# A change to a kernel

A Trainium2 kernel in Tile. Each change is traced through the code before it is run; then its result is given, and at the end why.

## The inputs

From the reference program:

~~~python
kernel_name = 'mk_seq_preln_d2_jaxref_r4_0e266a'
~~~

The reference program's inputs, by name, type and shape:

~~~text
L0_attn_x: float32 [1, 4096, 256]
L0_attn_Wk: float32 [64, 256]
L0_attn_Wv: float32 [64, 256]
L0_attn_Wq: float32 [64, 256]
L0_attn_fast_alpha: float32 []
L0_attn_slow_alpha: float32 []
L0_attn_nm_w1: float32 [128, 64]
L0_attn_nm_b1: float32 [128]
L0_attn_nm_w2: float32 [64, 128]
L0_attn_nm_b2: float32 [64]
L0_attn_ir_w1: float32 [64, 256]
L0_attn_ir_b1: float32 [64]
L0_attn_ir_w2: float32 [1, 64]
L0_attn_ir_b2: float32 [1]
L0_attn_pw: float32 [3, 256]
L0_attn_Wo: float32 [256, 64]
L0_attn_norm_w: float32 [64]
L0_ffn_w_router: float32 [256, 8]
L0_ffn_w1: float32 [8, 256, 1024]
L0_ffn_b1: float32 [8, 1024]
L0_ffn_w2: float32 [8, 1024, 256]
L0_ffn_b2: float32 [8, 256]
L1_attn_time_decay: float32 [256]
L1_attn_time_first: float32 [256]
L1_attn_W_tm: float32 [256, 768]
L1_attn_g1: float32 [256]
L1_attn_b1: float32 [256]
L1_attn_tmk: float32 [1, 1, 256]
L1_attn_tmv: float32 [1, 1, 256]
L1_attn_tmr: float32 [1, 1, 256]
L1_attn_W_cm: float32 [256, 1024]
L1_attn_W_cp: float32 [1024, 256]
L1_attn_g2: float32 [256]
L1_attn_b2: float32 [256]
L1_attn_cmk: float32 [1, 1, 256]
L1_attn_cmr: float32 [1, 1, 256]
L1_ffn_w1_w: float32 [1024, 256]
L1_ffn_w1_s: float32 [1024]
L1_ffn_w2_w: float32 [1024, 256]
L1_ffn_w2_s: float32 [1024]
L1_ffn_h1_w: float32 [1024, 1024]
L1_ffn_h1_s: float32 [1024]
L1_ffn_h2_w: float32 [1024, 1024]
L1_ffn_h2_s: float32 [1024]
L1_ffn_w3_w: float32 [256, 1024]
L1_ffn_w3_s: float32 [256]
~~~

## The kernel

This version passes the check below. Parts that the changes do not touch are left out, as marked.

~~~python
from contextlib import ExitStack
import concourse.bass as bass
import concourse.tile as tile
from concourse import mybir
from concourse.masks import make_identity
from concourse._compat import with_exitstack
F32 = mybir.dt.float32
I32 = mybir.dt.int32
F32R = mybir.dt.float32r
AF = mybir.ActivationFunctionType
ALU = mybir.AluOpType
AX = mybir.AxisListType
P = 128
S = 4096
D = 256
# ... lines 16 to 30 left out
for _name, _w in [
    ("alpha", 2), ("ir_b1", 1), ("ir_b2", 1), ("nm_b1", 1), ("nm_b2", 1), ("norm_w", 1),
    ("b1e", NE * FF // P), ("wd", 2), ("wu", 2), ("g1", 2), ("b1", 2), ("g2", 2), ("b2", 2),
    ("tm", 6), ("cmk", 2), ("cmr", 2), ("s1", 8), ("s2", 8), ("sh1", 8), ("sh2", 8), ("s3", D),
# ... lines 35 to 39 left out
def mk_seq_kernel(ctx: ExitStack, tc: tile.TileContext, a: dict, out: bass.AP):
# ... lines 41 to 69 left out
        o, _ = _COLS[name]
        return vec[:rows, o + i : o + i + 1]
    def cols(name):
        o, w = _COLS[name]
        return vec[:, o : o + w]
# ... lines 75 to 84 left out
    for o, nm in ((0, "WkT"), (DS, "WqT"), (2 * DS, "WvT"), (3 * DS, "pwT")):
# ... lines 86 to 90 left out
    for o, nm in ((0, "WvT"), (DS, "ir_w1T")):
# ... lines 92 to 95 left out
    o, _ = _COLS["ir_b1"]
# ... lines 97 to 112 left out
    def bcast(ap, shape):
        return ap.to_broadcast(shape)
    class Plan:
        def __init__(self, steps=()):
            self.steps = list(steps)
        def at(self, time, rank, step):
            self.steps.append((time, rank, len(self.steps), step))
        def run(self):
            for _, _, _, step in sorted(self.steps, key=lambda s: s[:3]):
                step()
    MIX, OUT, FEED, REST = range(4)
# ... lines 124 to 150 left out
    NF = FF // P
    a1 = ctx_a.enter_context(tc.tile_pool(name="a1", bufs=1))
    a2 = ctx_a.enter_context(tc.tile_pool(name="a2", bufs=2))
    al = cols("alpha")
# ... lines 155 to 164 left out
    with tc.tile_pool(name="pow", bufs=1) as tmp:
# ... lines 166 to 170 left out
        first = tmp.tile([P, P + 1], F32, name="first")
        nc.gpsimd.memset(first, 0.0)
        nc.gpsimd.memset(first[:, 0:1], 1.0)
        for f in range(2):
# ... lines 175 to 187 left out
            nc.vector.tensor_tensor_scan(pw, ab, first, 0.0, ALU.mult, ALU.add)
# ... lines 189 to 195 left out
    before = ac.tile([P, NE, NE], F32, name="before")
# ... lines 197 to 221 left out
    for r in range(2 * NE * S // (8 * P)):
        d, r = (xe_d, ys_d)[r * 8 * P // (NE * S)], r % (NE * S // (8 * P))
        nc.sync.dma_start(
            out=d[r * 8 * P : (r + 1) * 8 * P, :].rearrange("(p r) d -> p r d", r=8),
            in_=bcast(zero.unsqueeze(1), [P, 8, D]),
# ... lines 227 to 258 left out
        base=0, channel_multiplier=-1,
# ... lines 260 to 270 left out
    memory = {"ns": None, "n": 0}
    def moments(b, z, key, i):
# ... lines 273 to 277 left out
    def root(out, x, scale, eps):
        nc.vector.tensor_scalar(out, x, scale, eps, ALU.mult, ALU.add)
# ... lines 280 to 292 left out
    def project(b):
        z = zs[b]
        y = {}
        def mom(i):
            moments(b, y, "ln0", i)
        def roots():
            y["rs"] = a2.tile([P, NT], F32, tag="ln0_rs", name=f"ln0_rs_{b}")
            root(y["rs"], y["mv"][:, :, 1], 1.0, LN_EPS)
        def norm(i):
# ... lines 302 to 304 left out
        def flip(c):
            flipped(y, c, f"xnT_{b}")
        def keep(c):
# ... lines 308 to 359 left out
        def gates():
# ... lines 361 to 364 left out
            nc.vector.tensor_tensor(kd, us, bcast(ndec.unsqueeze(1), [P, NT, 2]), ALU.mult)
# ... lines 366 to 375 left out
        def keys():
            kq = z["KQ"] = KQ[b % 2]
            nc.vector.tensor_tensor(
                kq[:, :, 0, :], y["kq"][:, :, 0, :], bcast(y["rn"][:, :, 0:1], [P, NT, DS]),
                ALU.mult,
            )
        def queries():
            nc.vector.tensor_tensor(
                z["KQ"][:, :, 2:, :], bcast(y["kq"][:, :, 1:2, :], [P, NT, 2, DS]),
                bcast(y["rn"][:, :, 1:2].unsqueeze(3), [P, NT, 2, DS]), ALU.mult,
            )
        def ends():
            z["ke"] = a2.tile([P, NT, 2, DS], F32, tag="ke", name=f"ke_{b}", bufs=3)
            nc.vector.tensor_tensor(
                z["ke"], bcast(z["KQ"][:, :, 0:1, :], [P, NT, 2, DS]),
                bcast(kend.unsqueeze(1).unsqueeze(3), [P, NT, 2, DS]), ALU.mult,
            )
        def starts():
            ly = z["LY"] = a2.tile([P, NT, 2, 2, P], F32, tag="LY0", name=f"LY0_{b}")
            nc.vector.tensor_tensor(
                ly[:, :, :, 1, :DS], bcast(z["KQ"][:, :, 0:1, :], [P, NT, 2, DS]),
                bcast(y["kd"].unsqueeze(3), [P, NT, 2, DS]), ALU.mult,
            )
        def values():
            nc.vector.tensor_tensor(
                z["LY"][:, :, :, 1, DS:], bcast(z["v"].unsqueeze(2), [P, NT, 2, DS]),
                bcast(z["us"].unsqueeze(3), [P, NT, 2, DS]), ALU.mult,
            )
        def logits():
# ... lines 405 to 408 left out
            nc.vector.tensor_tensor(z["pr"], lg, bcast(mx.unsqueeze(2), [P, NT, 3]), ALU.subtract)
        def exps():
            nc.scalar.activation(z["pr"], z["pr"], AF.Exp)
        def shares():
# ... lines 413 to 416 left out
            nc.vector.tensor_tensor(pr, pr, bcast(sm.unsqueeze(2), [P, NT, 3]), ALU.mult)
            z["cr"] = a2.tile([P, NT, 2], F32, tag="cr", name=f"cr_{b}", bufs=4)
            nc.vector.tensor_tensor(
                z["cr"], pr[:, :, 0:2], bcast(al.unsqueeze(1), [P, NT, 2]), ALU.mult
            )
        def overlaps():
# ... lines 423 to 427 left out
            nc.vector.tensor_tensor(
                cw, z["pr"][:, :, 0:2], bcast(oma.unsqueeze(1), [P, NT, 2]), ALU.mult
            )
            nc.vector.tensor_tensor(cw, cw, bcast(qd.unsqueeze(2), [P, NT, 2]), ALU.mult)
        for t, rank, fn in (
            *((-42 + i / 2, REST, lambda i=i: mom(i)) for i in range(NT)), (-40.5, REST, roots),
            *((-38 + i / 2, REST, lambda i=i: norm(i)) for i in range(NT)),
            (-34, MIX, lambda: flip(0)), (-33.5, REST, lambda: keep(0)),
            (-33, MIX, lambda: flip(1)), (-32.5, REST, lambda: keep(1)),
            (-31, MIX, lambda: tokens_(0)), (-30.5, REST, lambda: keep_tokens(0)),
            (-30, MIX, lambda: tokens_(1)), (-29.5, REST, lambda: keep_tokens(1)),
            (-29, MIX, features), (-29, REST, squares), (-28.5, REST, keep_values),
            (-28, REST, gelus), (-27.25, REST, keep_gate),
            (-27.5, REST, norms), (-27, REST, logits), (-25, REST, keys), (-24, REST, queries),
            (-26, MIX, target1), (-25.5, REST, keep_target1), (-25, MIX, importance),
            (-24.5, REST, gates), (-24, MIX, target2), (-23.5, REST, keep_target2),
# ... lines 444 to 446 left out
        ):
            plan.at(4 * PACE * b + t, rank, fn)
    def factors(b, i):
# ... lines 450 to 452 left out
        def flip():
# ... lines 454 to 459 left out
        def keep():
# ... lines 461 to 471 left out
        def lower():
# ... lines 473 to 478 left out
            nc.vector.tensor_tensor(y["G"], bcast(y["pg"][:, 1:2, :], [P, 2, P]), cmask, ALU.mult)
# ... lines 480 to 559 left out
        for t, rank, fn in (
            (-13, MIX, flip), (-12.75, OUT, keep), (-12.5, OUT, decayed), (-9, MIX, gram),
            (-8.75, OUT, lower), (-6, MIX, lambda: turn(0)), (-5.75, OUT, lambda: keep_turn(0)),
            (26, MIX, flip_d), (26.25, OUT, keep_d), (31, MIX, write), (31.25, OUT, keep_write),
            (33, MIX, carry), (33.25, OUT, keep_carry), (34, MIX, read),
        ):
            plan.at(PACE * (NT * b + i) + t, rank, fn)
        for j in range(7):
            t = PACE * (NT * b + i) + 4 * j
            for f in range(2):
                plan.at(t + f / 2, FEED, lambda j=j, f=f: factor(j, f))
            plan.at(t + 1, OUT, lambda j=j: keep_factor(j))
            if j < 5:
                plan.at(t + 2.5, MIX, lambda j=j: turn(j + 1))
                plan.at(t + 2.75, OUT, lambda j=j: keep_turn(j + 1))
    def finish(b):
# ... lines 576 to 583 left out
        def scaled():
            y["o2"] = a1.tile([P, NT, 2, DS], F32, tag="o2", name=f"o2_{b}")
            nc.vector.tensor_tensor(
                y["o2"], z["pP"], bcast(z["cr"].unsqueeze(3), [P, NT, 2, DS]), ALU.mult
# ... lines 588 to 594 left out
        def spread():
            y["ub"] = a1.tile([P, NT, DS], F32, tag="ub", name=f"ub_{b}")
            nc.scalar.copy(y["ub"], bcast(y["er"].unsqueeze(2), [P, NT, DS]))
# ... lines 598 to 601 left out
        def updates():
            y["d0"] = a1.tile([DS, TB], F32, tag="d0", name=f"d0_{b}")
            nc.scalar.activation(y["d0"], y["pu"], AF.Identity, scale=-0.1, bias=one[:DS])
            y["d1"] = a1.tile([DS, TB], F32, tag="d1", name=f"d1_{b}")
            nc.vector.scalar_tensor_tensor(y["d1"], y["pu"], 0.1, z["nuT"], ALU.mult, ALU.mult)
        def neural():
            ns = z["ns"] = a2.tile([DS, TB], F32, tag="ns", name=f"ns_{b}")
            last = memory["ns"]
            nc.vector.tensor_tensor_scan(
                ns, y["d0"], y["d1"], 0.0 if last is None else last[:, TB - 1 : TB],
# ... lines 612 to 614 left out
        def reads():
            w2 = a1.tile([P, NT, 2, DS], F32, tag="w2", name=f"w2_{b}")
            nc.vector.tensor_tensor(
                w2, z["W"], bcast(z["cw"].unsqueeze(3), [P, NT, 2, DS]), ALU.mult
# ... lines 619 to 630 left out
        def add_neural():
            on = y["on"] = a1.tile([P, NT, DS], F32, tag="on", name=f"on_{b}")
            nc.vector.tensor_tensor(
                on, y["pn"], bcast(z["pr"][:, :, 2:3], [P, NT, DS]), ALU.mult
# ... lines 635 to 642 left out
        def norm_o():
            nc.vector.tensor_tensor(
                y["o"], y["o"], bcast(y["rm"].unsqueeze(2), [P, NT, DS]), ALU.mult
            )
        def flip_o():
            y["po"] = psb([DS, TB], f"po_{b}")
            for i in range(NT):
                nc.tensor.transpose(y["po"][:, i * P : (i + 1) * P], y["o"][:, i, :], ident)
        def keep_o():
            y["oT"] = a1.tile([DS, TB], F32, tag="oT", name=f"oT_{b}")
            nc.scalar.activation(
                y["oT"], y["po"], AF.Identity, scale=col("norm_w", rows=DS)
# ... lines 655 to 666 left out
        for t, rank, fn in (
            (56, REST, errors), (56.5, REST, offsets), (57, REST, squares), (57.5, REST, scaled),
            (59.5, REST, surprise), (61.5, REST, spread), (60.5, REST, reads), (61.5, REST, reads2),
            (63, MIX, flip_u), (63.5, REST, updates),
            (65, REST, neural), (68, MIX, flip_n), (68.5, REST, add_neural), (70, REST, squares_o),
            (71, REST, roots_o), (73, REST, norm_o), (75, MIX, flip_o), (75.5, REST, keep_o),
            (77, MIX, lambda: out_(0)), (77.5, REST, lambda: add_out(0)),
            (78, MIX, lambda: out_(1)), (78.5, REST, lambda: add_out(1)),
        ):
            plan.at(4 * PACE * b + t, rank, fn)
    def route(b):
# ... lines 678 to 680 left out
        def mom(i):
            moments(b, y, "ln1", i)
# ... lines 683 to 686 left out
        def roots():
            y["rs"] = a2.tile([P, NT], F32, tag="ln1_rs", name=f"ln1_rs_{b}")
            root(y["rs"], y["mv"][:, :, 1], 1.0, LN_EPS)
        def norm(i):
# ... lines 691 to 693 left out
        def flip(c):
            flipped(y, c, f"xr_{b}")
        def keep(c):
# ... lines 697 to 707 left out
        def below():
# ... lines 709 to 711 left out
            nc.vector.tensor_tensor(
                y["pr"], y["pl"], bcast(mx.unsqueeze(2), [P, NT, NE]), ALU.subtract
# ... lines 714 to 716 left out
        def probs():
# ... lines 718 to 721 left out
            nc.vector.tensor_tensor(pr, pr, bcast(sm.unsqueeze(2), [P, NT, NE]), ALU.mult)
            y["pj"], y["pi"] = bcast(pr.unsqueeze(2), sh), bcast(pr.unsqueeze(3), sh)
        def equal():
            y["eq"] = a1.tile(sh, F32, tag="eq", name=f"eq_{b}")
            nc.vector.tensor_tensor(y["eq"], y["pj"], y["pi"], ALU.is_equal)
            nc.vector.tensor_tensor(y["eq"], y["eq"], bcast(before.unsqueeze(1), sh), ALU.mult)
# ... lines 728 to 745 left out
        def places():
# ... lines 747 to 752 left out
            nc.vector.tensor_tensor(
                sp, sel[:, :, bs, :], bcast(pos.unsqueeze(1), [P, 2, NT, NE]), ALU.mult
# ... lines 755 to 773 left out
            after = a2.tile([P, 2 * NT], F32, tag="after", name=f"after_{b}")
# ... lines 775 to 782 left out
        def entries():
            sn = [P, NSLOT, 2 * NT]
            y["en"] = a1.tile(sn, F32, tag="en", name=f"en_{b}")
            nc.vector.tensor_tensor(
                y["en"], bcast(y["nr"].unsqueeze(1), sn), bcast(sid.unsqueeze(2), sn), ALU.is_equal
            )
            nc.vector.tensor_tensor(
                y["en"], y["en"],
                bcast(y["sf"].rearrange("p q i -> p (q i)").unsqueeze(1), sn), ALU.mult,
# ... lines 792 to 806 left out
        def gates():
            sg = a2.tile([P, 2, NT, NE], F32, tag="sp", name=f"sg_{b}")
            nc.vector.tensor_tensor(
                sg, sel[:, :, bs, :], bcast(y["pr"].unsqueeze(1), [P, 2, NT, NE]), ALU.mult
            )
            nc.vector.tensor_reduce(gate[:, :, bs], sg, AX.X, ALU.add)
        for t, rank, fn in (
            *((i / 2, REST, lambda i=i: mom(i)) for i in range(NT)), (1.5, REST, roots),
            *((3.5 + i / 2, REST, lambda i=i: norm(i)) for i in range(NT)),
            (6, MIX, lambda: flip(0)), (6.5, REST, lambda: keep(0)),
            (7, MIX, lambda: flip(1)), (7.5, REST, lambda: keep(1)),
            (9, MIX, logits), (9.5, REST, below), (12, REST, exps), (14, REST, probs),
            (15, REST, equal), (16, REST, ranks), (17, REST, chosen), (19, MIX, counts),
            (19.5, REST, places), (20.5, REST, lambda: sends(0)), (21.5, REST, lambda: sends(1)),
            (20.5, REST, firsts), (22, MIX, count_firsts), (22.5, REST, numbers), (23.5, REST, entries),
            (24.5, REST, table), (25, REST, gates),
        ):
            plan.at(4 * PACE * b + (ROUTE if b < NB - 1 else LAST) + t, rank, fn)
    def full_slots():
        y = {}
        def pick():
            sh, n = [P, NFULL, NE * NFULL], NE * NFULL
            full = a1.tile([P, NE, NFULL], F32, tag="full", name="full")
            nc.vector.tensor_tensor(full, bcast(run.unsqueeze(2), [P, NE, NFULL]), offs, ALU.subtract)
            nc.vector.tensor_scalar(full, full, float(SL), None, ALU.is_ge)
            full = full.rearrange("p e j -> p (e j)")
            rank = a1.tile([P, n], F32, tag="frank", name="frank")
            nc.vector.tensor_tensor_scan(rank, ones[:, :n], full, 0.0, ALU.mult, ALU.add)
            nc.vector.tensor_tensor(rank, rank, full, ALU.mult)
            at = a1.tile(sh, F32, tag="fat", name="fat")
            nc.vector.tensor_tensor(
                at, bcast(rank.unsqueeze(1), sh), bcast(sid[:, 1 : NFULL + 1].unsqueeze(2), sh),
                ALU.is_equal,
            )
            nc.vector.tensor_tensor(
                at, at, bcast(offs.rearrange("p e j -> p (e j)").unsqueeze(1), sh), ALU.mult
# ... lines 843 to 847 left out
            nc.vector.tensor_tensor(
                ge, bcast(y["off"][0:1].unsqueeze(2), [1, NFULL, NE]),
                bcast(ebase[0:1].unsqueeze(1), [1, NFULL, NE]), ALU.is_ge,
# ... lines 851 to 878 left out
        for t, rank, fn in (
            (25.2, REST, pick), (25.3, MIX, turn), (26, REST, marks), (26.5, MIX, before_),
            (27, REST, without),
        ):
            plan.at(4 * PACE * FULL + ROUTE + t, rank, fn)
    def gelu(out, x, bias):
        nc.scalar.activation(out, x, AF.Gelu_apprx_tanh, bias=bias)
    def full_slot(k, ups, downs):
        z = {}
        def tokens():
            z["e"] = nc.values_load(expk[0:1, k : k + 1], engines=[on.SP], min_val=0, max_val=NE - 1)
            z["row"] = nc.values_load(
                offk[0:1, k : k + 1], engines=[on.SP], min_val=0, max_val=NE * S - SL
            )
            if k < 2:
                if k == 0:
                    early["xg"] = a1.tile([P, NT, D], F32, tag="xn", name="xg_f")
                z["xg"] = early["xg"][:, NS2 * k : NS2 * (k + 1), :]
            else:
                z["xg"] = a1.tile([P, NS2, D], F32, tag=("vh", "hn")[k - 2], name=f"xg_f{k}")
            nc.sync.dma_start(
                out=z["xg"], in_=xe_d[bass.ds(z["row"], SL), :].rearrange("(i p) d -> p i d", p=P)
            )
        def fetch():
            z["w1"] = a2.tile([P, 2, FF], F32, tag="LY0", name=f"w1_f{k}")
            nc.sync.dma_start(
                out=z["w1"], in_=a["w1"][bass.ds(z["e"], 1)].rearrange("e (c p) h -> p (e c) h", p=P)
            )
            z["b1"] = me.tile([P, NF], F32, tag="b1", name=f"b1_f{k}", bufs=2)
            nc.sync.dma_start(out=z["b1"], in_=a["vecs"][:, bass.ds(z["e"] * NF + OB1, NF)])
            z["b2"] = me.tile([P, D], F32, tag="b2", name=f"b2_f{k}", bufs=2)
            nc.sync.dma_start(
                out=z["b2"], in_=a["b2"][bass.ds(z["e"], 1), :].to_broadcast([P, D])
            )
# ... lines 913 to 918 left out
        def flip():
# ... lines 920 to 925 left out
        def keep():
# ... lines 927 to 951 left out
        def store():
# ... lines 953 to 955 left out
        plan.at(FULL_AT, REST, tokens)
        if k == 0:
            plan.at(FULL_AT + 0.1, REST, fetch)
            plan.at(FULL_AT + 0.2, REST, fetch2)
        plan.at(ups[0] - 2, MIX, flip)
        plan.at(ups[0] - 1.5, OUT, keep)
        du, dd = (ups[1] - ups[0]) / NF, (downs[1] - downs[0]) / NF
        for h in range(NF):
            plan.at(ups[0] + du * h, FEED, lambda h=h: up(h))
            plan.at(ups[0] + du * (h + 1), OUT, lambda h=h: keep_up(h))
        for i in range(NS2):
            for q in range(NF // 2):
                plan.at(downs[0] + dd * (4 * i + q), FEED, lambda i=i, q=q: down(i, q))
            plan.at(downs[0] + dd * (4 * i + 4), OUT, lambda i=i: add(i))
        plan.at(downs[1] + 0.1, REST, store)
        return fetch, fetch2
    def table_end():
# ... lines 973 to 976 left out
        po = psb([1, NREST], "po_t")
        nc.tensor.matmul(po, ones[:, 0:1], slots[:, :NREST], start=True, stop=True)
        off = a1.tile([1, NREST], F32, tag="toff", name="off")
        nc.vector.tensor_copy(off, po)
# ... lines 981 to 983 left out
        nc.vector.tensor_tensor(
            ge, bcast(off.unsqueeze(2), sn), bcast(ebase[0:1].unsqueeze(1), sn), ALU.is_ge
# ... lines 986 to 993 left out
    NREST = NSLOT - NFULL
# ... lines 995 to 997 left out
    at = (
        ((END - 25, END - 17), (END - 17, END - 5)), ((END - 5, END + 3), (END + 3, END + 12.5)),
        ((END + 13, END + 21), (END + 21, END + 29)), ((END + 29, END + 37), (END + 37, END + 45)),
    )
# ... lines 1002 to 1017 left out
    rw = ctx_r.enter_context(tc.tile_pool(name="rw", bufs=1))
    mw = moe_stack.enter_context(tc.tile_pool(name="mw", bufs=2, side="right", reuse_waits="tile"))
    mt = moe_stack.enter_context(tc.tile_pool(name="mt", bufs=2, side="right", reuse_waits="tile"))
    FFW = (
        ("w1r", "w1T", 2, FF), ("w2r", "w2T", 2, FF), ("h1r", "h1T", NF, FF), ("h2r", "h2T", NF, FF),
        ("w3r", "w3T", NF, D),
    )
    CH = 1024
    flag = moe_c.tile([P, 1], F32, name="flag")
    flagi = moe_c.tile([1, 1], I32, name="flagi")
    FFP = [(nm, src, j, CH // n, n) for nm, src, k, n in FFW for j in range(0, k, CH // n)]
    odd = mt.tile([P, len(FFP)], F32, name="odd", bufs=1)
    def ff_check(plan, time, q):
        nm, src, j, kc, n = FFP[q]
        z = {}
        def load():
            z["t"] = mt.tile([P, kc, n], F32, tag="fft", name=f"fft_{q}", bufs=1)
            nc.sync.dma_start(
                out=z["t"], in_=a[src][j * P : (j + kc) * P, :].rearrange("(c p) n -> p c n", p=P)
            )
        def differences():
            r = mt.tile([P, kc, n], F32R, tag="ffr", name=f"ffr_{q}", bufs=1)
            nc.vector.tensor_copy(r, z["t"])
            nc.vector.tensor_tensor(z["t"], z["t"], r.bitcast(F32), ALU.not_equal)
            nc.vector.tensor_reduce(
                odd[:, q : q + 1], z["t"].rearrange("p c n -> p (c n)"), AX.X, ALU.max
            )
        for k, step in ((0, load), (9.5, differences)):
            plan.at(time + k, REST, step)
    def ff_flag():
        nc.vector.tensor_reduce(flag, odd, AX.X, ALU.max)
        pfl = psc([1, P], "pfl")
        nc.tensor.transpose(pfl, flag, ident)
        nc.vector.tensor_reduce(flag[0:1, :], pfl, AX.X, ALU.max)
        nc.vector.tensor_copy(flagi, flag[0:1, :])
    w_tm = rw.tile([P, 2, 3 * D], F32, name="w_tm")
# ... lines 1054 to 1060 stand in the diff
        turn, t = t // TURN, t % TURN
        for (t0, at0), (t1, at1) in zip(AMONG, AMONG[1:]):
            if t0 <= t < t1:
                return 13 * SLOT + 3 * SLOT * turn + at0 + (at1 - at0) * (t - t0) / (t1 - t0)
    def experts(slots, last):
        plan = Plan()
        s0 = slots[0]
        def slot(s):
            z = {}
            def fetch():
                e = nc.values_load(expi[0:1, s : s + 1], engines=[on.SP], min_val=0, max_val=NE - 1)
                z["row"] = nc.values_load(
                    offi[0:1, s : s + 1], engines=[on.Pool], min_val=0, max_val=NE * S - SL
                )
                z["xg"] = mt.tile([P, NS2, D], F32, tag="xg", name=f"xg_{s}", bufs=3)
                nc.gpsimd.dma_start(
                    out=z["xg"],
                    in_=xe_d[bass.ds(z["row"], SL), :].rearrange("(i p) d -> p i d", p=P),
                )
                z["w1"] = mw.tile([P, 2, FF], F32, tag="w1", name=f"w1_{s}")
                nc.sync.dma_start(
                    out=z["w1"], in_=a["w1"][bass.ds(e, 1)].rearrange("e (c p) h -> p (e c) h", p=P)
                )
                z["b1"] = mw.tile([P, NF], F32, tag="b1", name=f"b1_{s}", bufs=3)
                nc.sync.dma_start(out=z["b1"], in_=a["vecs"][:, bass.ds(e * NF + OB1, NF)])
                z["e"] = e
                z["b2"] = mw.tile([P, D], F32, tag="b2", name=f"b2_{s}", bufs=3)
                nc.sync.dma_start(out=z["b2"], in_=a["b2"][bass.ds(e, 1), :].to_broadcast([P, D]))
            def fetch2():
                z["w2"] = mw.tile([P, NF, D], F32, tag="w2", name=f"w2_{s}")
                nc.sync.dma_start(
                    out=z["w2"],
                    in_=a["w2"][bass.ds(z["e"], 1)].rearrange("e (c p) n -> p (e c) n", p=P),
                )
            def flip():
                z["pt"] = psa([P, 2, SL], f"pxg_{s}")
# ... lines 1097 to 1102 left out
            def keep():
# ... lines 1104 to 1128 left out
            def store():
# ... lines 1130 to 1133 left out
            plan.at(base - SLOT - NF + 0.5 if s > s0 + 1 else s - s0 - 20, REST, fetch)
            plan.at(base - 0.1 if s > s0 + 1 else s - s0 - 20, REST, fetch2)
            plan.at(base - NF + 0.5, MIX, flip)
            plan.at(base - NF + 1, OUT, keep)
            for h in range(NF):
                plan.at(base + h, FEED, lambda h=h: up(h))
                plan.at(base + h + 1, OUT, lambda h=h: keep_up(h))
            base += SLOT + (NF if s < last else 0)
            for i in range(NS2):
                for k in range(NF // 2):
                    plan.at(base + 4 * i + k, FEED, lambda i=i, k=k: down(i, k))
                plan.at(base + 4 * i + 4, OUT, lambda i=i: add(i))
            plan.at(base + NF, REST, store)
# ... lines 1147 to 1151 left out
        for k, (w, nm) in enumerate(((w_tm, "W_tm"), (w_cm, "W_cm"), (w_cp, "W_cp"))):
            plan.at(
                40 + 20 * k, REST,
                lambda w=w, nm=nm: nc.sync.dma_start(
                    out=w, in_=a[nm].rearrange("(c p) n -> p c n", p=P)
                ),
            )
        for q in range(len(FFP)):
            ff_check(plan, 12 * q, q)
        plan.at(12 * len(FFP) + 4, REST, ff_flag)
        return plan
    def other_slots(s):
        if s < NREST:
            with tc.If(n_slots > s):
                with tc.manual_schedule():
                    experts([s], s).run()
                other_slots(s + 1)
    TC = 256
    NC = S // TC
    NI = TC // P
    mhalf = moe_c.tile([P, 2, NI], F32, name="mhalf")
    nc.gpsimd.memset(mhalf, -0.5)
    def root_of(rs, var):
        nc.vector.tensor_scalar(rs, var, LN_EPS, None, ALU.add)
        nc.gpsimd.tensor_tensor(rs, rs, mhalf[:, 0, :], ALU.pow)
    def half_tanh(x):
        nc.scalar.activation(x, x, AF.Tanh, scale=0.5)
    def tokens(d, n):
        return d[n * TC : (n + 1) * TC, :].rearrange("(i p) d -> p i d", p=P)
    TURN = 22
    WHEN = dict(
        load=2, gathers=(-2, -1, 0, 1), combine=12, moments=13, roots=13, norm_a=14, norm_i=14,
        flip_a=16, keep_a=16, flip_i=17, keep_i=17, project=(19, 26, 34), share=(18, 25, 33),
        mix=(20, 27, 35),
        maxima=26, steps=27, decays=28, sums=29, logs=30, differences=31, sides=32, weights=34,
        gates=37, values=36, state=37, total=38, invert=(41, 42, 43, 43), divide=44, gated=45,
# ... lines 1188 to 1194 stand in the diff
        c1 = own.enter_context(tc.tile_pool(name="c1", bufs=1))
        c2 = own.enter_context(tc.tile_pool(name="c2", bufs=2))
        at = plan.at
        omt = cc.tile([P, 6], F32, name="omt")
        nc.vector.tensor_scalar(omt, cols("tm"), -1.0, 1.0, ALU.mult, ALU.add)
        omk = cc.tile([P, 2], F32, name="omk")
        nc.vector.tensor_scalar(omk, cols("cmk"), -1.0, 1.0, ALU.mult, ALU.add)
        omr = cc.tile([P, 2], F32, name="omr")
        nc.vector.tensor_scalar(omr, cols("cmr"), -1.0, 1.0, ALU.mult, ALU.add)
        carry = {}
        for nm, start in (("m", NEG_INF), ("s", 0.0), ("bb", NEG_INF), ("aa", 0.0)):
            carry[nm] = cc.tile([P, 2, 1], F32, name=f"carry_{nm}")
            nc.gpsimd.memset(carry[nm], start)
        zs = [{} for _ in range(NC)]
        def stats(srcs, nm, part):
            n = len(srcs)
            sb = c2.tile([P, n, 6], F32, tag=f"st_{part}", name=f"{nm}_st")
            mv = c2.tile([P, n, 2], F32, tag=f"mv_{part}", name=f"{nm}_mv")
            for i, x in enumerate(srcs):
                nc.vector.bn_stats(out=sb[:, i, :], in_=x)
                nc.vector.bn_aggr(out=mv[:, i, :], in_=sb[:, i, :])
            return mv
        def normed(srcs, mv, rs, nm):
            y = c2.tile([P, NI, D], F32, tag="tok", name=nm)
            for i, x in enumerate(srcs):
                nc.vector.tensor_scalar(
                    y[:, i, :], x, mv[:, i, 0:1], rs[:, i : i + 1], ALU.subtract, ALU.mult
                )
            return y
        def flipped(src, nm):
            pt = psb([P, 2, TC], nm)
            for c in range(2):
                for i in range(NI):
                    nc.tensor.transpose(
                        pt[:, c, i * P : (i + 1) * P], src[:, i, c * P : (c + 1) * P], ident
                    )
            return pt
        def fetch(n):
            z = zs[n]
            def load():
                if n == 0:
                    z["x"] = cc.tile([P, NI, D], F32, name="xt_0")
                else:
                    z["x"] = c2.tile([P, NI, D], F32, tag="x", name=f"xt_{n}", bufs=5)
                nc.sync.dma_start(out=z["x"], in_=tokens(x1_d, n))
            def gather(q, i):
                if q == 0 and i == 0:
                    z["yg"] = c1.tile([P, 2, NI, D], F32, tag="yg", name=f"yg_{n}")
                t = n * NI + i
                nc.gpsimd.indirect_dma_start(
                    out=z["yg"][:, q, i, :], out_offset=None, in_=ys_d,
                    in_offset=bass.IndirectOffsetOnAxis(ap=placei[:, q, t : t + 1], axis=0),
                )
            base = TURN * n
            at(base + WHEN["load"], REST, load)
            for q in range(2):
                for i in range(NI):
                    at(base + WHEN["gathers"][2 * q + i], REST, lambda q=q, i=i: gather(q, i))
        def time_mix(n):
            z = zs[n]
            base = TURN * n
            def combine():
                x = z["xs"] = [z["x"][:, i, :] for i in range(NI)]
                for q in range(2):
                    for i in range(NI):
                        t = n * NI + i
# ... lines 1261 to 1264 left out
            def moments():
                z["mv"] = stats(z["xs"], f"ln2_{n}", "t")
            def roots():
                rs = z["rs"] = c2.tile([P, 2, NI], F32, tag="rs_t", name=f"rs_t_{n}")
# ... lines 1269 to 1288 left out
            def keep_i():
                xiT = z["xiT"] = c2.tile([P, 2, TC], F32, tag="fT", name=f"xiT_{n}")
                for c in range(2):
                    nc.scalar.activation(
                        xiT[:, c, :], z["pi"][:, c, :], AF.Identity, scale=col("g1", c),
                        bias=col("b1", c),
                    )
            def share(j):
                z["xm", j] = c2.tile([P, 2, TC], F32, tag="xm", name=f"xm_{n}_{j}", bufs=1)
                for h in range(2):
                    nc.scalar.activation(
                        z["xm", j][:, h, :], z["xaT"][:, h, :TC], AF.Identity,
                        scale=omt[:, 2 * j + h : 2 * j + h + 1],
# ... lines 1302 to 1318 left out
            for rank, step in (
                (REST, combine), (REST, moments), (REST, roots), (REST, norm_a), (MIX, flip_a),
                (REST, keep_a), (REST, norm_i), (MIX, flip_i), (REST, keep_i),
            ):
                at(base + WHEN[step.__name__], rank, step)
            for j in range(3):
                at(base + WHEN["project"][j], MIX, lambda j=j: project(j))
                at(base + WHEN["share"][j], REST, lambda j=j: share(j))
                at(base + WHEN["mix"][j], REST, lambda j=j: mix(j))
        def wkv(n):
# ... lines 1329 to 1337 left out
            def keep(nm, y):
                nc.vector.tensor_copy(carry[nm], y[:, :, -1:])
            def maxima():
                m = with_last("wm", "m")
                for h in range(2):
                    nc.vector.tensor_tensor_scan(
                        m[:, h, 1:], bcast(col("wd", h), [P, TC]), z["kvr", 0][:, h, :],
                        carry["m"][:, h, :], ALU.add, ALU.max,
                    )
                keep("m", m)
# ... lines 1348 to 1360 left out
            def sums():
# ... lines 1362 to 1367 left out
                keep("s", s_)
            def logs():
                nc.scalar.activation(z["eb"], z["s"], AF.Ln, bias=eps8)
            def differences():
                bb = with_last("wa", "bb")
                nc.vector.tensor_tensor(bb[:, :, 1:], z["m"][:, :, 1:], z["eb"], ALU.add)
                keep("bb", bb)
# ... lines 1375 to 1389 left out
            def weights():
                nc.scalar.activation(z["e1"], z["e1"], AF.Exp)
                nc.scalar.activation(z["d"], z["d"], AF.Exp, scale=-1.0)
# ... lines 1393 to 1402 left out
            def state():
# ... lines 1404 to 1409 left out
                keep("aa", aa)
# ... lines 1411 to 1431 left out
            for rank, step in (
                (REST, maxima), (REST, steps), (REST, decays), (REST, sums), (MIX, logs),
                (REST, differences), (REST, sides), (REST, weights), (REST, gates), (REST, values),
                (REST, state), (REST, total), (REST, divide), (REST, gated), (REST, result),
            ):
                at(base + WHEN[step.__name__], rank, step)
            for q in range(4):
                at(base + WHEN["invert"][q], REST, lambda q=q: invert(q))
        def channel_mix(n, turn):
            z = zs[n]
            base = TURN * turn
            def flip_back():
                if n == 0:
                    nc.scalar.copy(z["x2T"][:, :, 0:1], zs[NC - 1]["x2T"][:, :, TC : TC + 1])
                z["px"] = psc([P, NI, D], f"px2_{n}")
                for i in range(NI):
# ... lines 1448 to 1452 left out
            def moments():
                z["mv"] = stats([z["px"][:, i, :] for i in range(NI)], f"ln4_{n}", "c")
            def roots():
                z["rs"] = c2.tile([P, NI], F32, tag="rs_c", name=f"rs_c_{n}")
                root_of(z["rs"], z["mv"][:, :, 1])
            def norm():
                z["xn"] = normed(
                    [z["px"][:, i, :] for i in range(NI)], z["mv"], z["rs"], f"xc_{n}"
                )
            def flip():
                z["pc"] = flipped(z["xn"], f"xcT_{n}")
            def keep():
                xnT = z["xnT"] = c2.tile([P, 2, TC], F32, tag="fT", name=f"xcT_{n}")
                for c in range(2):
                    nc.scalar.activation(
                        xnT[:, c, :], z["pc"][:, c, :], AF.Identity, scale=col("g2", c),
                        bias=col("b2", c),
                    )
            def shares():
                z["xk"] = c1.tile([P, 2, TC], F32, tag="xk", name=f"xk_{n}")
                z["rr"] = c1.tile([P, 2, TC], F32, tag="rr", name=f"rr_{n}")
                for t, w in ((z["rr"], omr), (z["xk"], omk)):
                    for c in range(2):
                        nc.scalar.activation(
                            t[:, c, :], z["x2T"][:, c, :TC], AF.Identity, scale=w[:, c : c + 1]
# ... lines 1478 to 1488 left out
            def mix(g, h):
                nc.vector.scalar_tensor_tensor(
                    z["k2"][:, g, h], z["pk", g, h], col("cmk", h),
                    bcast(z["xk"][:, h : h + 1, :], [P, 2, TC]), ALU.mult, ALU.add,
# ... lines 1493 to 1522 left out
            def flip_out():
                z["py"] = psb([P, NI, D], f"py_{n}")
                for i in range(NI):
# ... lines 1526 to 1532 left out
            for rank, name, step in (
                (MIX, "flip_back", flip_back), (REST, "moments_c", moments), (REST, "roots_c", roots),
                (REST, "norm_c", norm), (MIX, "flip_c", flip), (REST, "keep_c", keep),
                (REST, "shares", shares), (REST, "share_r", share_r), (OUT, "gate_r", gate_r),
                (REST, "gated_c", gated), (REST, "total_c", total), (MIX, "flip_out", flip_out),
                (REST, "result_c", result),
            ):
                at(base + WHEN[name], rank, step)
            for (g, h), t in zip(((0, 0), (0, 1), (1, 0), (1, 1)), WHEN["up"]):
                at(base + t, MIX, lambda g=g, h=h: up(g, h))
                for q, step in ((1, mix), (2, relu), (2, square)):
                    at(base + t + q, REST, lambda step=step, g=g, h=h: step(g, h))
            for (c, half), t in zip(((0, 0), (0, 1), (1, 0), (1, 1)), WHEN["down"]):
                at(base + t, MIX, lambda c=c, half=half: down(c, half))
        chunks = []
        for n in range(NC):
            fetch(n)
# ... lines 1550 to 1552 left out
            chunks.append((n, lambda z=zs[n]: z["x"], TURN * (n or NC) + WHEN["done"]))
        return chunks
    def ff_split(own, plan):
        d2 = own.enter_context(tc.tile_pool(name="d2", bufs=2))
        at = plan.at
        TP = 2 * TC
        banks = [0]
        def psf(shape, name):
            banks[0] += 1
            if banks[0] % 4:
                return psa(shape, name)
            return ps.tile(shape, F32, tag="p", name=name, bufs=1)
        def halves(tag, shape, nm, bufs=None):
            return [
                d2.tile(shape, F32R, tag=f"{tag}{u}", name=f"{nm}_{u}", bufs=bufs) for u in ("hi", "lo")
# ... lines 1568 to 1573 left out
        def pair(p, two, base):
            z = {"part": {}}
            def moments(g):
                n, x, _ = two[g]
                st = d2.tile([P, NI, 6], F32, tag="st", name=f"ln5_st_{n}", bufs=1)
                mv = z["mv"] = d2.tile([P, NI, 2], F32, tag="mv", name=f"ln5_mv_{n}", bufs=1)
                for i in range(NI):
                    nc.vector.bn_stats(out=st[:, i, :], in_=x()[:, i, :])
                    nc.vector.bn_aggr(out=mv[:, i, :], in_=st[:, i, :])
            def roots(g):
                z["rs"] = d2.tile([P, NI], F32, tag="rs", name=f"ln5_rs_{two[g][0]}", bufs=1)
                root_of(z["rs"], z["mv"][:, :, 1])
            def norm(g):
                n, x, _ = two[g]
                z["xn"] = d2.tile([P, NI, D], F32, tag="xn", name=f"xf_{n}", bufs=1)
                for i in range(NI):
# ... lines 1590 to 1593 left out
            def flip(g):
                z["pt"] = psf([P, 2, TC], f"xfT_{two[g][0]}")
                for c in range(2):
                    for i in range(NI):
# ... lines 1598 to 1600 left out
                        )
            def keep(g):
                if g == 0:
                    z["x"] = halves("x", [P, 2, TP], f"xf_p{p}", 1)
                hi, lo = (x[:, :, g * TC : (g + 1) * TC] for x in z["x"])
                nc.scalar.copy(hi, z["pt"])
                nc.vector.tensor_tensor(lo, z["pt"], hi.bitcast(F32), ALU.subtract)
            def fetch(q):
                w = d2.tile([P, FF], F32R, tag="part", name=f"part_{p}_{q}", bufs=4)
                if q < 4:
                    v = w.rearrange("p (i c n) -> p i c n", i=2, c=2)
                    cut = slice(2 * q * P, 2 * (q + 1) * P)
                    srcs = [(v[:, i], a[nm][:, cut]) for i, nm in enumerate(("w1T", "w2T"))]
                else:
                    if q < 4 + 2 * NF:
                        nm, j = ("h1T", "h2T")[(q - 4) // NF], (q - 4) % NF
                        src = a[nm][:, j * P : (j + 1) * P]
                    else:
                        j = q - 4 - 2 * NF
                        src = a["w3T"][j * FF // 2 : (j + 1) * FF // 2, :]
                    v = w.rearrange("p (c n) -> p c n", n=src.shape[1])
                    srcs = [(v, src)]
                z["part"][q] = v
                for o, src in srcs:
                    nc.gpsimd.dma_start(out=o, in_=src.rearrange("(c p) n -> p c n", p=P))
            def first(j):
                for i in range(2):
                    z["h0", j, i] = psf([P, TP], f"pf{i}_{p}_{j}")
                    for c in range(2):
                        product(
                            z["h0", j, i], z["part"][j // 2][:, i, c, (j % 2) * P : (j % 2 + 1) * P],
                            z["x"], c, 2,
                        )
            def layer(l, src, j, half):
                nm = ("sh1", "sh2")[l]
                if half == 0:
# ... lines 1637 to 1656 stand in the diff
                    nc.vector.scalar_tensor_tensor(
                        h, z["h0", j, 1], col("s2", j), sl, ALU.mult, ALU.mult
# ... lines 1659 to 1664 stand in the diff
            def again(g):
# ... lines 1666 to 1692 stand in the diff
                            t + 2 * j + half, FEED,
# ... lines 1694 to 1703 stand in the diff
        d2 = own.enter_context(tc.tile_pool(name="d2", bufs=2))
        def part(nm, k, j, n, q):
            t = d2.tile([P, k, n], F32, tag="w", name=f"{nm}_{q}_{j}", bufs=3)
            nc.sync.dma_start(
                out=t, in_=a[nm][:, j * n : (j + 1) * n].rearrange("(c p) n -> p c n", p=P)
            )
            return t
        w3s = load_rows(d1, "w3s", a["w3T"])
        for b in range(NB):
            xb = d1.tile([P, NT, D], F32, tag="x", name=f"xb_{b}")
            nc.sync.dma_start(
                out=xb, in_=x2_d[b * TB : (b + 1) * TB, :].rearrange("(i p) d -> p i d", p=P)
            )
            xn = d1.tile([P, NT, D], F32, tag="xn", name=f"xg_{b}")
            layernorm(d2, [xb[:, i, :] for i in range(NT)], xn, f"ln6_{b}")
            xnT = d1.tile([P, 2, TB], F32, tag="xnT", name=f"xgT_{b}")
            to_features(xn, NT, lambda c, pt: nc.vector.tensor_copy(xnT[:, c, :], pt), f"xgT_{b}")
            cur = d2.tile([P, NF, TB], F32, tag="h", name=f"g0_{b}")
            for j in range(NF):
                p1 = psa([P, TB], f"pg1_{b}_{j}")
                p2 = psb([P, TB], f"pg2_{b}_{j}")
                for pp, nm in ((p1, "w1T"), (p2, "w2T")):
                    w = part(nm, 2, j, P, b)
                    for c in range(2):
                        nc.tensor.matmul(pp, w[:, c, :], xnT[:, c, :], start=(c == 0), stop=(c == 1))
                sl = d2.tile([P, TB], F32, tag="sl", name=f"gl_{b}_{j}")
                nc.scalar.activation(sl, p1, AF.Silu, scale=col("s1", j))
                nc.vector.scalar_tensor_tensor(cur[:, j, :], p2, col("s2", j), sl, ALU.mult, ALU.mult)
            for nm, src in (("sh1", "h1T"), ("sh2", "h2T")):
                nxt = d2.tile([P, NF, TB], F32, tag="h", name=f"g{nm}_{b}")
                for j in range(NF):
                    w = part(src, NF, j, P, b)
                    pp = psa([P, TB], f"pg{nm}_{b}_{j}")
                    for k in range(NF):
                        nc.tensor.matmul(
                            pp, w[:, k, :], cur[:, k, :], start=(k == 0), stop=(k == NF - 1)
                        )
                    nc.scalar.activation(nxt[:, j, :], pp, AF.Gelu, scale=col(nm, j))
                cur = nxt
            ot = d1.tile([P, NT, D], F32, tag="ot", name=f"og_{b}")
            for i in range(NT):
# ... lines 1745 to 1750 left out
                nc.vector.tensor_tensor(ot[:, i, :], pp, cols("s3"), ALU.mult)
                nc.gpsimd.tensor_tensor(ot[:, i, :], ot[:, i, :], xb[:, i, :], ALU.add)
            nc.sync.dma_start(
                out=out[b * TB : (b + 1) * TB, :].rearrange("(i p) d -> p i d", p=P), in_=ot
# ... lines 1755 to 1758 left out
    later = [s for s in front.steps if s[0] >= CUT]
    both = first_slots()
    for t, rank, _, step in front.steps[: len(front.steps) - len(later)]:
        both.at(among(t), rank, step)
# ... lines 1763 to 1767 left out
    with ExitStack() as own:
# ... lines 1769 to 1771 left out
        for n, x, time in chunks:
            plan.at(time, REST, lambda n=n, x=x: nc.sync.dma_start(out=tokens(x2_d, n), in_=x()))
        for p in range(NC // 2):
            two = chunks[2 * p : 2 * p + 2]
            pair(p, two, two[1][2])
# ... lines 1777 to 1783 left out
def kernel(**inputs):
# ... lines 1785 to 1797 left out
    parts = {
# ... lines 1799 to 1816 left out
        "sh1": chunks(g[M1 + "h1_s"]),
        "sh2": chunks(g[M1 + "h2_s"]),
        "s3": spread(g[M1 + "w3_s"]),
# ... lines 1820 to 1859 left out
~~~

## The check

Each version is built for the chip and then run in the instruction-level simulator with its race detector on. The run must end, and the outputs must be finite and agree with the reference within bounds. A version can fail by a data race, a semaphore race, a deadlock, NaN or inf, wrong values, a read of memory that it has not written, or a refusal by the build. The simulator fills memory that was never written with NaN and refuses most reads of bytes that still belong to an earlier tile. Tile gives a tile its slot at its first write; tiles of one tag take their slots in the order in which the code first writes them, while other ready work may be reordered; a deadlock over slots is found when the kernel is built. The race detector takes semaphore waits and drains, with what follows from them, as order. Queue order serves between TensorE's matmuls and transposes, except in the row-tile case below; on another engine it does not order a compute instruction's write after an earlier compute instruction's read, whatever the distance. It also counts as data races, when nothing orders them, two engines on one PSUM bank and 32-partition quadrant, reads included; two matmuls from different row tiles of one tiling mode into one bank and quadrant; and two Pool instructions in which different Q7 cores both read or both write the same 16 partitions, the cores being counted from each operand's start partition. A wait on an engine's compute instruction covers its earlier compute instructions. Most reads of SBUF or PSUM bytes last written under another tensor's name are refused, padding included.

## Change 1, to the kernel above

~~~diff
--- before.py
+++ after.py
@@ -1054,7 +1054,7 @@
     w_cm = rw.tile([P, 2, FF], F32, name="w_cm")
     w_cp = rw.tile([P, NF, D], F32, name="w_cp")
     SLOT = 2 * NF
-    CUT = 126
+    CUT = 120
     NSURE = 2 * S // SL + 3 - NFULL
     AMONG = ((0, 0.0), (6, 8.3), (7, 9.5), (8, 12.5), (12, 24.5), (22, 3.0 * SLOT))
     def among(t):
@@ -1188,7 +1188,7 @@
         result=46,
         flip_back=48, moments_c=50, roots_c=50, norm_c=51.5, shares=53, flip_c=54, keep_c=54,
         up=(57, 58, 60, 61), share_r=60, gate_r=61, down=(66, 67, 68, 69), gated_c=69, total_c=71,
-        flip_out=73, result_c=74, done=81,
+        flip_out=73, result_c=74, done=75,
     )
     def mixing(own, plan):
         cc = own.enter_context(tc.tile_pool(name="cc", bufs=1))
@@ -1637,20 +1637,23 @@
                     z[nm, j] = psf([P, TP], f"p{nm}_{p}_{j}")
                 for k in range(half * NF // 2, (half + 1) * NF // 2):
                     product(z[nm, j], z["part"][4 + NF * l + j][:, k, :], z[src], k, NF)
-            def last(i):
-                if i % 2 == 0:
-                    z["po"] = psf([P, NI, D], f"pf3_{p}_{i}")
-                for k in range(NF):
+            def last(i, ks):
+                if ks[0] == 0 and i < 3:
+                    z["po", i] = psf([P, D] if i < 2 else [P, NI, D], f"pf3_{p}_{i}")
+                if i == 2 and ks[0] == 0:
+                    z["po", 3] = z["po", 2][:, 1, :]
+                    z["po", 2] = z["po", 2][:, 0, :]
+                for k in ks:
                     for u in range(2):
                         nc.tensor.matmul(
-                            z["po"][:, i % 2, :], z["sh2"][u][:, k, i * P : (i + 1) * P],
+                            z["po", i], z["sh2"][u][:, k, i * P : (i + 1) * P],
                             z["part"][4 + 2 * NF + k // 4][:, k % 4, :],
                             start=(k == 0 and u == 0), stop=(k == NF - 1 and u == 1),
                         )
             def act(nm, j):
                 if j == 0:
                     z[nm] = halves("h", [P, NF, TP], f"{nm}_{p}")
-                h = d2.tile([P, TP], F32, tag="hf", name=f"hf_{nm}_{p}_{j}")
+                h = z[nm, "h", j] = d2.tile([P, TP], F32, tag="hf", name=f"hf_{nm}_{p}_{j}", bufs=3)
                 if nm == "h0":
                     sl = d2.tile([P, TP], F32, tag="sl", name=f"sl_{p}_{j}")
                     nc.scalar.activation(sl, z["h0", j, 0], AF.Silu, scale=col("s1", j))
@@ -1659,6 +1662,8 @@
                     )
                 else:
                     nc.scalar.activation(h, z[nm, j], AF.Gelu, scale=col(nm, j))
+            def split(nm, j):
+                h = z[nm, "h", j]
                 hi, lo = z[nm]
                 nc.scalar.copy(hi[:, j, :], h)
                 nc.vector.tensor_tensor(lo[:, j, :], h, hi[:, j, :].bitcast(F32), ALU.subtract)
@@ -1666,27 +1671,30 @@
                 n = two[g][0]
                 z["xo", g] = d2.tile([P, NI, D], F32, tag="xo", name=f"xo_{n}")
                 nc.sync.dma_start(out=z["xo", g], in_=tokens(x2_d, n))
-            def scale(g):
-                z["ot"] = d2.tile([P, NI, D], F32, tag="ot", name=f"ot_{two[g][0]}")
+            def scale(i):
+                g, i = i // NI, i % NI
+                if i == 0:
+                    z["ot"] = d2.tile([P, NI, D], F32, tag="ot", name=f"ot_{two[g][0]}")
                 nc.vector.tensor_tensor(
-                    z["ot"], z["po"], bcast(cols("s3").unsqueeze(1), [P, NI, D]), ALU.mult
+                    z["ot"][:, i, :], z["po", NI * g + i], cols("s3"), ALU.mult
                 )
             def store(g):
                 nc.vector.tensor_tensor(z["ot"], z["ot"], z["xo", g], ALU.add)
                 nc.sync.dma_start(out=tokens(out, two[g][0]), in_=z["ot"])
             for g in range(2):
                 for t, rank, step in (
-                    (1, REST, moments), (1, REST, roots), (2, REST, norm), (5, MIX, flip),
-                    (5, REST, keep),
+                    (1, REST, moments), (1, REST, roots), (2, REST, norm), (4.5, MIX, flip),
+                    (4.5, REST, keep),
                 ):
                     at(two[g][2] + t, rank, lambda step=step, g=g: step(g))
-                for t, rank, step in ((45, REST, again), (49, OUT, scale), (50, REST, store)):
+                for t, rank, step in ((44, REST, again), (49, REST, store)):
                     at(base + t + 2 * g, rank, lambda step=step, g=g: step(g))
             for j in range(NF):
-                at(base + 7 + j, FEED, lambda j=j: first(j))
-                at(base + 8 + j, OUT, lambda j=j: act("h0", j))
+                at(base + 6 + j, FEED, lambda j=j: first(j))
+                at(base + 7 + j, OUT, lambda j=j: act("h0", j))
+                at(base + 7 + j + (1.2 if j < NF - 1 else 0.1), OUT, lambda j=j: split("h0", j))
             for l, src in ((0, "h0"), (1, "sh1")):
-                t = base + 15 + 2 * NF * l
+                t = base + 14 + 2 * NF * l
                 for j in range(NF):
                     for half in range(2):
                         at(
@@ -1694,10 +1702,17 @@
                             lambda l=l, src=src, j=j, half=half: layer(l, src, j, half),
                         )
                     at(t + 2 * j + 2, OUT, lambda l=l, j=j: act(("sh1", "sh2")[l], j))
+                    at(t + 2 * j + (2.1 if j < NF - 1 else 2), OUT, lambda l=l, j=j: split(("sh1", "sh2")[l], j))
+            at(base + 46, FEED, lambda: last(0, range(NF - 2)))
+            at(base + 46.5, FEED, lambda: last(1, range(NF - 2)))
+            at(base + 47, FEED, lambda: last(0, range(NF - 2, NF)))
+            at(base + 47, FEED, lambda: last(1, range(NF - 2, NF)))
+            for i in range(2, 2 * NI):
+                at(base + 46 + i, FEED, lambda i=i: last(i, range(NF)))
             for i in range(2 * NI):
-                at(base + 47 + i, FEED, lambda i=i: last(i))
+                at(base + (48 if i < 2 else 47 + i), OUT, lambda i=i: scale(i))
             for q in range(4 + 2 * NF + 2):
-                at(base + 2 * q + (2.6 if q == 2 else 1.3), MIX, lambda q=q: fetch(q))
+                at(base + 2 * q + (1.6 if q == 2 else 0.3), MIX, lambda q=q: fetch(q))
         return pair
     def ff_whole(own):
         d1 = own.enter_context(tc.tile_pool(name="d1", bufs=1))
~~~

### Trace

**Step 1. Hunks in order.**
- `CUT` goes from 126 to 120. This moves the split of `front.steps` between `later` and the plan `both`.
- `done` goes from 81 to 75. It shifts the x2 store and, through `two[1][2]`, every pair's `base`.
- `last(i, ks)`: the PSUM tiles become `z["po", 0]` and `z["po", 1]` of [P, D], plus one [P, NI, D] tile for i = 2 and 3. This gives three `psf` calls per pair where there were two.
- `act` keeps `h` in `z[nm, "h", j]`, tag `hf` with bufs=3. The new `split` makes `hi` and `lo`.
- `scale(i)` works per token block and writes `z["ot"][:, i, :]`, tag `ot`.
- Times: flip/keep 4.5, again 44, store 49, first 6+j, layers from 14, last 46 to 49, scale 48 to 50, fetch 0.3 or 1.6.

**Step 2. `CUT` and `done`.**
`result_c=74` is still before `done=75`, so `tokens(x2_d, n)` is stored after the step that makes the result in program order. `moments` follows at done + 1. `again` at base + 44 reads x2_d long after. The `front` steps and the tail of `among`'s use are partly left out, so nothing is concluded about `CUT`.

**Step 3. Does `split` come before each reader?**
- h0: act j at base+7+j, split j at base+8.2+j, and split 7 at 14.1.
- First trip: act 0 at 7, split 0 at 8.2.
- Middle trip: act 3 at 10, split 3 at 11.2.
- End: act 7 at 14 (OUT), split 7 at 14.1, split 6 at 14.2.
- `layer(0, "h0", 0, 0)` at 14 (FEED) reads k = 0..3, split by 11.2. Half 1 at 15 reads k = 4..7, split by 14.2.
- sh1: split 6 at 28.1, split 7 at 30 (OUT, added after its act). Layer 1 starts at 30 in FEED, after OUT.
- sh2: split 6 at 44.1, split 7 at 46 (OUT). `last(0, range(6))` is at 46 (FEED) and the k = 6, 7 parts are at 47.

Every read of `hi` and `lo` follows its write. At most three `hf` tiles overlap (h0: 5, 6 and 7 near 13 to 14.2, with 5 released at 13.2), so bufs=3 holds.

**Step 4. The `h` halves, two slots.**
sh2's first write is at 32.1 into h0's slot, and h0's last read is layer 0 at 29. The next pair's h0 is first written at 44+8.2 = 52.2, and sh1's last read is at 45. The next sh1 is written at 60.1, and sh2's last read is at 49. No cycle over slots appears here.

**Step 5. `part`, four slots.**
Fetch q is at 2q+0.3, or 5.6 for q = 2.
- `first` uses part 0 at 6 and 7, and fetch 4 is at 8.3.
- Layer part q is last read at 2q+7, and fetch q+4 is at 2q+8.3.
- Parts 20 and 21 are fetched at 40.3 and 42.3 and read up to `last(3)` at 49.
- The next pair's fetch 2 is at 44+5.6 = 49.6 and its fetch 3 at 50.3, if pairs are 2·TURN = 44 apart.

Program order is respected, so no deadlock arises from this tag.

**Step 6. PSUM in `last`.**
`last(0, range(6))` allocates po 0, and `last(1, range(6))` allocates po 1 at 46.5. Two accumulation groups are then open at once. The Trainium skill's PSUM page warns that a second `first_mm` in one bank and quadrant clears the first group's bits. Here they are separate tiles, each padded to a bank, so the warning does not apply. For i = 2 and 3 one bank is shared, but group 2 stops at 48 before group 3 starts at 49. Its data stays, since only bits are cleared. `scale(2)` at 49 (OUT) reads that bank before `last(3)` (FEED) writes it, and Tile orders a same-bank pair within a tensor. The names work: `z["po", 2]` is replaced by its view after `z["po", 3]` is taken.

**Step 7. Operands of `scale`.**
Output `z["ot"][:, i, :]` is [P, D], the input `z["po", ...]` is [P, D] in PSUM, and `cols("s3")` is [P, D] in SBUF. That is one PSUM input on VectorE, which is legal.

**Step 8. `z["ot"]` between `scale` and `store`: is the right tile still under that key?**
The key is `z["ot"]`, with no g in it. `scale` sets it anew when the local i is 0:
`g, i = i // NI, i % NI` then `if i == 0: z["ot"] = d2.tile(...)`.
NI = TC // P = 2, so `scale(0)` and `scale(2)` both set it.

Times from `at(base + (48 if i < 2 else 47 + i), OUT, ...)`:
- scale(0): 48, OUT
- scale(1): 48, OUT
- scale(2): 49, OUT
- scale(3): 50, OUT

Store comes from `(49, REST, store)` with `base + t + 2 * g`:
- store(0): 49, REST
- store(1): 51, REST

`Plan.run` sorts by `s[:3]`, that is time, rank, index. `MIX, OUT, FEED, REST = range(4)` gives OUT 1 and REST 3. At base+49 the order is scale(2), last(3), store(0). The times are integer sums on both sides, so the tie is exact.

Thus scale(2) rebinds `z["ot"]` to the tile of the pair's second chunk and writes only `[:, 0, :]`. Then store(0) runs:
`nc.vector.tensor_tensor(z["ot"], z["ot"], z["xo", g], ALU.add)`
It reads all of the second tile, `[:, 1, :]` included. The only writer of that half is scale(3), at 50, later in program order.

**Step 9. Could a reordering save it?**
Tile takes dependencies from the traced order. In that order store(0)'s read of the half precedes scale(3)'s write, so scale(3) waits for store(0). Nothing earlier wrote those bytes under this tile's name. The first chunk's `ot` tile, holding the right sums, is never stored at all.

**Step 10. Which failure is met first?**
The add reads 256 fp32 per partition that this tile has not written. In the first pair the slot is either untouched or holds an earlier tensor's bytes, and in later pairs it holds an older `ot`. Each is a refused read or NaN. Wrong values would follow too: chunk 0's rows of a pair get chunk 1's products, and scale(2)'s half gets both `xo` terms. The bad read comes before any comparison.

**Step 11. Weighing.**
Steps 3 to 7 close on order, slots and banks. The `front` steps, partly left out, leave `CUT` open. Step 8 is certain on every schedule, in the very first pair: store(0) reads `z["ot"]` after scale(2) has rebound it and before scale(3) fills its second half. The forecast is a read of memory that was never written or still holds another tile's data, with NaN as the less likely form of the same read.

Verdict before the run: it reads memory that it has not written, or goes out of bounds (chance of passing: 3 in 100).

### Result

The version read memory that it had not written, or went out of bounds.

~~~text
RuntimeError: Attempt to read data for sbuf tensor ot_2_11716 (id: 1790) accessed memory that's potentially conflicting with
  - y_f2_6131 (line 950, id: 1134)
  - hT_f3_6173 (line 938, id: 1144)
~~~

## Trying a fix

Step 8 found it: ot_2_11716 is the first pair's second-chunk tile, read whole by store(0) at base+49 before scale(3). y_f2_6131 and hT_f3_6173 are the slot's earlier owners. A repair must key the tile by g; delaying scale(2) would only move times.

~~~diff
--- before.py
+++ after.py
@@ -1675,11 +1675,11 @@
                 g, i = i // NI, i % NI
                 if i == 0:
-                    z["ot"] = d2.tile([P, NI, D], F32, tag="ot", name=f"ot_{two[g][0]}")
+                    z["ot", g] = d2.tile([P, NI, D], F32, tag="ot", name=f"ot_{two[g][0]}")
                 nc.vector.tensor_tensor(
-                    z["ot"][:, i, :], z["po", NI * g + i], cols("s3"), ALU.mult
+                    z["ot", g][:, i, :], z["po", NI * g + i], cols("s3"), ALU.mult
                 )
             def store(g):
-                nc.vector.tensor_tensor(z["ot"], z["ot"], z["xo", g], ALU.add)
-                nc.sync.dma_start(out=tokens(out, two[g][0]), in_=z["ot"])
+                nc.vector.tensor_tensor(z["ot", g], z["ot", g], z["xo", g], ALU.add)
+                nc.sync.dma_start(out=tokens(out, two[g][0]), in_=z["ot", g])
             for g in range(2):
                 for t, rank, step in (
~~~

Under its own key, store(0) reads the tile that scale(0) and scale(1) filled at 48, and store(1) at 51 reads the one filled at 49 and 50. Two tiles overlap and tag ot has two slots, so no space is added. What remains is the open pair of po groups across MIX steps at 47, whose bank count is not printed, and the moved CUT; either could show a slot deadlock. Both look less likely than a pass. Chance of passing: 85 in 100.

The patched version passed the check.

The pass bears out the cause and cures the fault: each chunk's `ot` tile is written whole and stored; the patched version was not run on a chip. No order is added, and no overlap or part of the change is given up. "A repair must key the tile by g" and "delaying scale(2) would only move times" are false: with `scale(2)` placed after `store(0)` and before `scale(3)`, one key would serve. The printed lines show no further place to mend.

## Why change 1 failed

The deciding rule is the check's refusal of bytes that still belong to an earlier tile; the order that meets it comes from `Plan.run`. Before the change `scale(g)` wrote the whole tile at 49+2g and `store(g)` ran at 50+2g, so each store preceded the next rebinding of `z["ot"]`.

By the code the result on a chip would be wrong too (not run): the first chunk's products are never stored.

The trace in hindsight. The forecast was right, and for the right cause; Step 8 decided it. Step 3 is false in "At most three `hf` tiles overlap (h0: 5, 6 and 7": split 5 is at 13.2 and act 7 at 14, so by planned times only two are live together (5 and 6, then 6 and 7); bufs=3 still holds. Step 9's "right sums" is false: the first chunk's `ot` tile holds only the scaled products, since `xo` is never added to it. Step 10 left open "untouched or holds an earlier tensor's bytes"; the message settles it as earlier tiles. Its "chunk 0's rows of a pair get chunk 1's products" holds only for the rows of block 0; the rows of block 1 would get the half that `scale(3)` has not yet written. Step 2 left `CUT` open because of left-out lines; the patched version keeps 120 and passes in the simulator. Step 5's spacing of 44 rests on partly unseen chunk order. The run showed no second fault.

To carry over. When a per-chunk step is split into per-block steps that share one dictionary key, sort the new steps with the consumer by time, rank and index, and check which tile the key holds when each consumer runs and whether all of it is written.
